# A change to a kernel

A Trainium2 kernel in raw Bass. Each change is traced through the code before it is run; then its result is given, and at the end why.

## The inputs

From the reference program:

~~~python
kernel_name = 'mk_conv_preact_d1_conv_nchw192_ee3bb5'
~~~

The reference program's inputs, by name, type and shape:

~~~text
x: float32 [8, 192, 128, 128]
L0_conv_Wi: float32 [64, 192]
L0_conv_bi: float32 [64]
L0_conv_W_ih: float32 [192, 64]
L0_conv_W_hh: float32 [192, 64]
L0_conv_b_ih: float32 [192]
L0_conv_b_hh: float32 [192]
L0_conv_Wo: float32 [192, 64]
L0_conv_bo: float32 [192]
~~~

## The kernel

This version passes the check below. Parts that the changes do not touch are left out, as marked.

~~~python
import concourse.bass as bass
from concourse import mybir
from contextlib import ExitStack
def gru_scan_2d_kernel(nc: bass.Bass, x, wi_t, bi, w_ih_t, w_hh_t, b_ih, b_hh, wo_t, bo,
                       avg_part, sel_low, sel_high_a, sel_high_b, out):
    fp32 = mybir.dt.float32
    ALU = mybir.AluOpType
    ACT = mybir.ActivationFunctionType
    B, C, HH, WW = x.shape
    D = wi_t.shape[1]
    P = 128
    EPS = 1e-5
    PX = HH * WW
    PAIRS = B // 2
    T = WW
    N2 = 2 * HH
    HALF = WW // 2
    TILE = 512
    ROWS = TILE // WW
    TILES = PX // TILE
    XW = 3 * TILE
    BW = 16
    NB = WW // BW
    CLOW = P
    CHIGH = C - CLOW
    SPART = C * PX // P
    CHUNK = 768
    CPI = SPART // CHUNK
    CHUNKS = 2 * CPI
    BNF = CHUNK // 2
    NSTAT = 2 * CPI
    N_WEIGHT_LOADS = 6 + 2 * (7 + 3 * 4)
    WSLOTS = 9
    SXS = 6
    XPS = 3
    XFS = 3
    HSLOTS = 10
    BLOCKS = TILES // 2
    TSLOTS = 16
    EDGE = 32
    assert 2 * CHUNKS == T and CHIGH == D == 64 and HH == WW == P
    x_px = x.rearrange("b c h w -> b c (h w)")
    out_px = out.rearrange("b c h w -> b c (h w)")
    x_flat = x.rearrange("b c h w -> b (c h w)").rearrange("b (p m) -> b p m", p=P)
    seq_next = nc.dram_tensor("seq_next", [P, NB, HH, BW], fp32).ap()
    ident_dram = nc.dram_tensor("ident_dram", [D, D], fp32).ap()
    hsum_last = [nc.dram_tensor(f"hsum_last{i}", [P, NB, HH, BW], fp32).ap() for i in range(2)]
    S_GROUPS, S_MEANS, S_CHANNELS, S_ROOT, S_BIAS = (64, 65), 66, 67, 68, 69
    EXTRA_STATS = (16, 28, 40, 52)
    stats_at = {}
    for t in range(2, CHUNKS):
        for place in range(3 if t in EXTRA_STATS else 2):
            stats_at[t, place] = (len(stats_at) // 2, len(stats_at) % 2)
    assert len(stats_at) == 2 * CHUNKS
    PROJECT_FROM = 71
    project_at = {PROJECT_FROM + 7 * m // 4: m for m in range(TILES)}
    project_ends = {t if t + 1 in project_at else t + 1: m for t, m in project_at.items()}
    project_tile = [j if k == 0 else TILES - 1 - j for j in reversed(range(TILES // 2)) for k in range(2)]
    UNITS = 3 * TILES
    finish_tile_of = [j if k == 0 else TILES - 1 - j for j in range(TILES // 2) for k in range(2)]
    FIRST_UNIT_AT = 6
    ACT_UNITS_UNTIL = 69
    unit_at = {t: t - FIRST_UNIT_AT for t in range(FIRST_UNIT_AT, ACT_UNITS_UNTIL)}
    N_ACT = len(unit_at)
    N_DVE = UNITS - N_ACT
    crowded = [t for t in project_at][2::3]
    for t in range(PROJECT_FROM, T):
        if len(unit_at) < UNITS and (t not in project_at or t in crowded):
            unit_at[t] = len(unit_at)
    assert len(unit_at) == UNITS and max(project_ends) < T and max(unit_at) + 2 < T and N_ACT % 3 == 0
    last_unit_at = {t: t - FIRST_UNIT_AT for t in range(FIRST_UNIT_AT, FIRST_UNIT_AT + UNITS)}
    def units_of(g):
        return last_unit_at if g + 1 == PAIRS else unit_at
    def act_units(g):
        return UNITS if g + 1 == PAIRS else N_ACT
    x_back_at, hsum_back_at, out_at = [], [], []
    for g in range(PAIRS):
        unit_step = {u: t for t, u in units_of(g).items()}
        x_back_at.append({unit_step[3 * n] - 4: n for n in range(TILES)})
        hsum_back_at.append({unit_step[6 * q] - 5: q for q in range(TILES // 2)})
        out_at.append({unit_step[3 * n + 2] + 1: n for n in range(TILES)})
    x_next_at = {t - 4: m for t, m in project_at.items()}
    seq_out_at = {t + 1: m // 2 for t, m in project_ends.items() if m % 2 == 1}
    SQUARES = (64, 32, 16, 0)
# ... lines 85 to 89 left out
    def square_pieces(k):
        p = SQUARES[k]
        q = SQUARES[k - 1] if k else HH
        pieces = [(slice(p // BW, q // BW), slice(p, HH))]
        if k:
            pieces.append((slice(q // BW, NB), slice(p, q)))
        return pieces
    BORDER = [(slice(1, NB), slice(8, 16)), (slice(0, 1), slice(16, HH)), (slice(0, 1), slice(0, 16)),
              (slice(1, NB), slice(0, 8))]
    BORDER_STEPS = [(120, 124), (T, 120), (T, T), (T, T)]
    FIRST_BORDER_AT = 125
    clear_at = {}
    for k, at in ((0, 101), (1, 117), (2, 124)):
# ... lines 103 to 107 left out
    CLEARS = len(clear_at) + len(BORDER)
# ... lines 109 to 112 left out
    DUOS = BLOCKS // 2
    duos = [[tuple(order[2 * n:2 * n + 2]) for n in range(DUOS)] for order in block_order]
    assert [second_home[j] for j in block_order[1][:7]] == list(range(WSLOTS, WSLOTS + 7))
    FIRST_CLEARS = [(DUOS, 7 * XW, NB * HH * BW), (DUOS + 1, 0, 2 * XW), (DUOS + 2, 2 * XW, 4 * XW),
                    (DUOS + 3, 4 * XW, 6 * XW), (DUOS + 4, 6 * XW, 7 * XW)]
    SX_FREE_AT = DUOS + 5
    ctx = ExitStack()
    with ctx:
        def sb(name, shape, dt=fp32):
            return ctx.enter_context(nc.sbuf_tensor(name, shape, dt))
        def sem(name):
            return ctx.enter_context(nc.semaphore(name))
# ... lines 125 to 162 left out
        same = [[first_rstd_w[:, (2 * k + m) * P:(2 * k + m + 1) * P] for m in range(2)] for k in range(2)]
# ... lines 164 to 172 left out
        at = (XPS + XFS) * XW
# ... lines 174 to 181 left out
        at = (XPS + XFS) * XW
        xe += [work[:, at + s * XW:at + (s + 1) * XW].rearrange("p (k n) -> p k n", k=3) for s in range(2)]
        xe += [seq[:, 0, EDGE:HH, :].rearrange("p r w -> p (r w)").rearrange("p (k n) -> p k n", k=3)]
        XE_XF = XPS + NB - 1
        XE_HS = XE_XF + XFS
# ... lines 187 to 198 left out
        bank = [ctx.enter_context(nc.psum_tensor(f"bank{i}", [P, TILE], fp32)) for i in range(8)]
# ... lines 200 to 208 left out
        w_loaded = sem("w_loaded")
        w_zeroed = sem("w_zeroed")
        w_ready = sem("w_ready")
        block_loaded = [sem(f"block_loaded{i}") for i in range(WSLOTS + HSLOTS)]
        block_counted = sem("block_counted")
        first_dve = sem("first_dve")
        first_pe = sem("first_pe")
        first_root = sem("first_root")
        same_made = sem("same_made")
        same_ready = sem("same_ready")
        duo_crossing = sem("duo_crossing")
        duo_projected = sem("duo_projected")
        seq_by_act = sem("seq_by_act")
        seq_by_dve = sem("seq_by_dve")
        sx_loaded = [sem(f"sx_loaded{i}") for i in range(SXS)]
        sx_used = sem("sx_used")
        xp_loaded = [sem(f"xp_loaded{i}") for i in range(XPS)]
        xp_used = sem("xp_used")
        high_ready = sem("high_ready")
        straight_ready = sem("straight_ready")
        staged = sem("staged")
        stage_stored = [sem(f"stage_stored{i}") for i in range(2)]
        seq_fetched = [sem(f"seq_fetched{i}") for i in range(3)]
        border_fetched = [sem(f"border_fetched{i}") for i in range(4)]
        hsum_dumped = [sem(f"hsum_dumped{i}") for i in range(3)]
        border_dumped = [sem(f"border_dumped{i}") for i in range(4)]
        hsum_cleared = sem("hsum_cleared")
        hs_loaded = [sem(f"hs_loaded{i}") for i in range(2)]
        xf_loaded = [sem(f"xf_loaded{i}") for i in range(XFS)]
        xf_stored = [sem(f"xf_stored{i}") for i in range(XFS)]
        unit_ready = sem("unit_ready")
        unit_begun = sem("unit_begun")
        ident_zeroed = sem("ident_zeroed")
        ident_written = sem("ident_written")
        ident_loaded = sem("ident_loaded")
        unit_added = sem("unit_added")
        unit_finished = sem("unit_finished")
# ... lines 246 to 267 left out
        NSD = 16
        NSP = 3
        NFD = 15
        NFP = 3
        ACT_PARTS = (4, 2)
        DVE_PARTS = (0, 2)
        def first_parts(per, n):
            return per[0] * min(n, DUOS) + per[1] * max(n - DUOS, 0)
        def state_before(g, t):
            return (T + 1) * g + t + 1
        def units_by_act(g, u):
            return N_ACT * (g - 1) + min(u, act_units(g))
        def units_by_dve(g, u):
            return N_DVE * (g - 1) + max(u - act_units(g), 0)
# ... lines 282 to 294 left out
        def as_pair(buf, c):
            return buf.rearrange("p (s d) -> p s d", d=2) if c == 0 else buf.rearrange("p (d b w) -> p d b w", d=2, b=NB)
        def rows_of(i):
            first = ROWS * i
            if first < HALF:
                return slice(2 * first, 2 * (first + ROWS) - 1, 2)
            top = 2 * (T - 1 - first) + 1
            low = top - 2 * ROWS
            return slice(top, low if low >= 0 else None, -2)
        def rows_among_eight(i):
            return slice(0, 2 * ROWS - 1, 2) if ROWS * i < HALF else slice(2 * ROWS - 1, None, -2)
        def eight_rows(q):
            return slice(2 * ROWS * q, 2 * ROWS * (q + 1))
        def columns(rows, side):
            v = rows.rearrange("p b r (w s) -> p r b w s", s=2)
            return v[:, :, :, :, 0] if side == 0 else v[:, :, ::-1, ::-1, 1]
        def natural(ps, side):
            return ps.rearrange("p (r s b w) -> p r s b w", r=ROWS, s=2, b=NB)[:, :, side]
        def blocked(ps, side):
            return ps.rearrange("p (b r w s) -> p r b w s", b=NB, r=ROWS, s=2)[:, :, :, :, side]
        def half(tile, side):
            rows = tile.rearrange("p (r w) -> p r w", r=ROWS)
            rows = rows[:, :, 0:HALF] if side == 0 else rows[:, :, WW - 1:HALF - 1:-1]
            return rows.rearrange("p r (b w) -> p r b w", b=NB)
        LOW = slice(0, D)
        HIGH = slice(D, P)
        HALVES = (LOW, HIGH)
        def image_lanes(g, a, n):
            return (LOW, HIGH)[a], (LOW, HIGH)[1 - a if 3 * n < act_units(g) else a]
        def unit_bias(u):
            return bo_high[:, 0:1] if u % 3 == 2 else bo_unit[:, u % 3:u % 3 + 1]
        def first_out(k, a, lower):
            lanes = HALVES[lower if a == 0 else 1 - lower]
            ps = first_ps[2 * (k % 3) + a][lanes, :]
            return lanes, ps.rearrange("p (b r w) -> p b r w", b=NB, r=ROWS)
        def first_rows(image, n, a, lower):
            return rows_of(duos[image][n][a] + (TILES // 2) * lower)
        block = ctx.enter_context(nc.Block())
        @block.sync
        def _(sp):
            def load_x(tile, pair, i, loaded):
                px = slice(i * TILE, (i + 1) * TILE)
                images = slice(2 * pair, 2 * pair + 2)
                sp.dma_start(tile[:, 0:2, :], x_px[images, 0:CLOW, px].rearrange("b c n -> c b n")).then_inc(loaded, 16)
                for k in range(2):
                    sp.dma_start(tile[k * D:(k + 1) * D, 2, :], x_px[2 * pair + k, CLOW:C, px]).then_inc(loaded, 16)
            def load_chunk(pair, n):
                k = CHUNKS * (pair - 1) + n
                if n >= SXS:
                    sp.wait_ge(sx_used, k - SXS + 1)
                elif pair == 1:
                    sp.wait_ge(duo_projected, SX_FREE_AT)
                else:
                    sp.wait_ge(xp_used, TILES * (pair - 1))
                src = x_flat[2 * pair + n % 2, :, n // 2 * CHUNK:(n // 2 + 1) * CHUNK]
                sp.dma_start(sx[:, k % SXS, :], src).then_inc(sx_loaded[k % SXS], 16)
            def load_next_x(pair, m):
                k = TILES * (pair - 1) + m
                if m < XPS:
                    sp.wait_ge(sx_used, CHUNKS * pair)
                else:
                    sp.wait_ge(xp_used, k - XPS + 1)
                load_x(xp[:, k % XPS], pair, project_tile[m], xp_loaded[k % XPS])
            def store_seq(pair, q):
                k = TILES // 2 * (pair - 1) + q
                sp.wait_ge(staged, 2 * (k + 1))
                rows = eight_rows(TILES // 2 - 1 - q)
                sp.dma_start(seq_next[:, :, rows, :], stage[:, k % 2]).then_inc(stage_stored[k % 2], 16)
            def fetch_seq(g, k):
                for c in range(2):
                    sp.wait_ge(x_z_ready[c], T * g + grown_at[k] + 1)
                stored = TILES // 2 * g + TILES // 2 - SQUARES[k] // (2 * ROWS)
                for a in range(2):
                    sp.wait_ge(stage_stored[a], 16 * ((stored + 1 - a) // 2))
                for blocks, rows in square_pieces(k):
                    sp.dma_start(seq[:, blocks, rows, :], seq_next[:, blocks, rows, :]).then_inc(seq_fetched[k], 16)
            def dump_hsum(g, k):
                for c in range(2):
                    sp.wait_ge(h_added[c], T * g + grown_at[k] + 1)
                for blocks, rows in square_pieces(k):
                    sp.dma_start(hsum_last[g % 2][:, blocks, rows, :], hsum[:, blocks, rows, :])\
                      .then_inc(hsum_dumped[k], 16)
            def fetch_border(g, i):
                for c in range(2):
                    sp.wait_ge(x_z_ready[c], T * g + BORDER_STEPS[i][c])
                stored = TILES // 2 * (g + 1) - (i == 0)
                for a in range(2):
                    sp.wait_ge(stage_stored[a], 16 * ((stored + 1 - a) // 2))
                blocks, rows = BORDER[i]
                sp.dma_start(seq[:, blocks, rows, :], seq_next[:, blocks, rows, :]).then_inc(border_fetched[i], 16)
            def dump_border(g, i):
                for c in range(2):
                    sp.wait_ge(h_added[c], T * g + BORDER_STEPS[i][c])
                blocks, rows = BORDER[i]
                sp.dma_start(hsum_last[g % 2][:, blocks, rows, :], hsum[:, blocks, rows, :])\
                  .then_inc(border_dumped[i], 16)
            def load_hsum(g, q):
                k = TILES // 2 * (g - 1) + q
                if q == 0:
                    for a in range(3):
                        sp.wait_ge(hsum_dumped[a], 16 * len(square_pieces(a)) * g)
                    for i in range(4):
                        sp.wait_ge(border_dumped[i], 16 * g)
                if k >= 2:
                    sp.wait_ge(unit_ready, 6 * (k - 1))
                sp.dma_start(hs[:, k % 2], hsum_last[(g - 1) % 2][:, :, eight_rows(q), :]).then_inc(hs_loaded[k % 2], 16)
            def load_x_again(g, n):
                k = TILES * (g - 1) + n
                if k >= XFS:
                    sp.wait_ge(xf_stored[k % XFS], 32 * (k // XFS))
                i = finish_tile_of[n]
                px = slice(i * TILE, (i + 1) * TILE)
                for a in range(2):
                    src = x_px[2 * (g - 1) + a, :, px].rearrange("(k c) n -> c k n", k=3)
                    sp.dma_start(xf[image_lanes(g, a, n)[1], k % XFS], src).then_inc(xf_loaded[k % XFS], 16)
            def store_out(g, n):
                k = TILES * (g - 1) + n
                s = k % XFS
                sp.wait_ge(unit_added, units_by_act(g, 3 * (n + 1)))
                if units_by_dve(g, 3 * (n + 1)):
                    sp.wait_ge(unit_finished, units_by_dve(g, 3 * (n + 1)))
                i = finish_tile_of[n]
                px = slice(i * TILE, (i + 1) * TILE)
                for a in range(2):
                    dst = out_px[2 * (g - 1) + a, :, px].rearrange("(k c) n -> c k n", k=3)
                    sp.dma_start(dst, xf[image_lanes(g, a, n)[0], s]).then_inc(xf_stored[s], 16)
            def load_last(i):
# ... lines 422 to 424 left out
                elif s < XPS:
                    sp.wait_ge(xp_used, TILES * (PAIRS - 1))
                elif s < XE_XF:
                    for c in range(2):
# ... lines 429 to 495 left out
        def _(pool):
# ... lines 497 to 502 left out
            def inverse_root(g):
                pool.wait_ge(half_ready, 1)
                pool.wait_ge(stat_dve, NSD * (g - 1) + 6)
                pool.tensor_tensor(sm[:, 5, :], sm[:, 0, :], minus_half[:, :], ALU.pow).then_inc(stat_root, 1)
            def clear(blocks, rows):
                pool.memset(hsum[:, blocks, rows, :], 0.0).then_inc(hsum_cleared, 1)
            def clear_border(g, i):
                pool.wait_ge(border_dumped[i], 16 * g)
                clear(*BORDER[i])
            def make_v(g, t, c):
                pool.wait_ge(z_ready[c], T * g + t + 1)
                pool.tensor_tensor(v[:, c, :], z[:, c, :], h[:, c, (t + 1) % 2, :], ALU.mult).then_inc(v_ready[c], 1)
            def add_h(g, t, c):
                pool.wait_ge(h_ready[c], state_before(g, t + 1))
                if T * g + t + c > 0:
                    pool.wait_ge(h_added[1 - c], T * g + t + c)
                px = pair_of(hsum, c, t)
                pool.tensor_tensor(px, px, as_pair(h[:, c, t % 2, :], c), ALU.add).then_inc(h_added[c], 1)
# ... lines 521 to 527 left out
            for g in range(PAIRS):
# ... lines 529 to 535 left out
                if g > 0:
                    for i in (0, 2, 3):
                        clear_border(g, i)
                pool.wait_ge(hsum_cleared, len(FIRST_CLEARS) + CLEARS * g)
                add_h(g, 0, 0)
                make_v(g, 2, 1)
# ... lines 542 to 550 left out
                for t in range(4, T):
# ... lines 552 to 557 left out
                    if g + 1 < PAIRS and t in clear_at:
                        k, blocks, rows = clear_at[t]
                        pool.wait_ge(hsum_dumped[k], 16 * len(square_pieces(k)) * (g + 1))
                        clear(blocks, rows)
        @block.scalar
        def _(act):
            act.wait_ge(w_zeroed, 1)
            def load(dst, src):
                act.dma_start(dst, src).then_inc(w_loaded, 16)
# ... lines 567 to 600 left out
            def project_first():
                for image in range(2):
                    act.wait_ge(first_dve, NFD * (image + 1))
                    for n in range(DUOS):
                        act.wait_ge(duo_projected, DUOS * image + n + 1)
                        for a in range(2 if image == 0 else 1):
                            for lower in range(2):
                                lanes, ps = first_out(DUOS * image + n, a, lower)
                                act.activation(seq[HALVES[1 - image], :, first_rows(image, n, a, lower), :], ps,
                                               ACT.Identity, bias=bseq_first[lanes, image:image + 1])\
                                   .then_inc(seq_by_act, 1)
            def project_next(pair, m):
                k = TILES * (pair - 1) + m
                s = k // 2 % 2
                act.wait_ge(xp_used, k + 1)
                if m % 2 == 0 and k >= 4:
                    act.wait_ge(stage_stored[s], 16 * (k // 4))
# ... lines 618 to 630 left out
            def add_bias(g, u):
                k = TILES * (g - 1) + u // 3
                act.wait_ge(unit_ready, UNITS * (g - 1) + u + 1)
                act.activation(xf[:, k % XFS, u % 3, :], unit_ps[:, :], ACT.Identity, bias=unit_bias(u))\
                   .then_inc(unit_added, 1)
            def gate_r(g, t, c):
                act.wait_ge(pre_r[c], T * g + t + 1)
                act.activation(r[:, c, :], rx_ps[c][:, 0:N2], ACT.Sigmoid, bias=brz[:, 0:1]).then_inc(r_ready[c], 1)
            def gate_z(g, t, c):
                act.wait_ge(pre_z[c], T * g + t + 1)
                act.activation(z[:, c, :], z_ps[c][:, 0:N2], ACT.Sigmoid, bias=brz[:, 1:2]).then_inc(z_ready[c], 1)
            def gate_n(g, t, c):
                act.wait_ge(t2_ready[c], T * g + t + 1)
                act.activation(hn_ps[c][:, 0:N2], r[:, c, :], ACT.Tanh, bias=bih[:, 2:3]).then_inc(n_ready[c], 1)
            def scan(g):
                for t in range(T):
                    gate_r(g, t, 0)
                    gate_z(g, t, 0)
                    gate_r(g, t, 1)
                    gate_n(g, t, 0)
                    gate_z(g, t, 1)
                    gate_n(g, t, 1)
                    if g > 0 and t in units_of(g) and units_of(g)[t] < act_units(g):
                        add_bias(g, units_of(g)[t])
                    if g + 1 < PAIRS and t in project_ends:
                        project_next(g + 1, project_ends[t])
            def store_last(i):
                s = i % TSLOTS
                act.wait_ge(x_finished, i + 1)
                px = slice(i * TILE, (i + 1) * TILE)
                images = slice(2 * (PAIRS - 1), 2 * PAIRS)
                act.dma_start(out_px[images, 0:CLOW, px].rearrange("b c n -> c b n"), xe[s][:, 0:2, :])\
                   .then_inc(xe_stored[s], 16)
                for k in range(2):
                    act.dma_start(out_px[2 * (PAIRS - 1) + k, CLOW:C, px], xe[s][k * D:(k + 1) * D, 2, :])\
                       .then_inc(xe_stored[s], 16)
# ... lines 667 to 675 left out
        def _(pe):
            pe.wait_ge(w_loaded, 16 * N_WEIGHT_LOADS)
            def group_means(g):
                pe.wait_ge(stat_dve, NSD * (g - 1) + 2)
                pe.matmul(stat_ps[:, 0:2], s_avg[:, :], mv[:, :, 0], start=True, stop=True).then_inc(stat_pe, 1)
            def channel_stats(g):
                pe.wait_ge(stat_dve, NSD * (g - 1) + 5)
                pe.matmul(stat_ps[:, 8:10], s_low[:, :], mv[:, 0, :], start=True, stop=True)
                pe.matmul(stat_ps[:, 10:12], s_low[:, :], mv[:, 1, :], start=True, stop=True)
                pe.matmul(stat_ps[:, 12:14], s_ha[:, :], mv[:, 0, :], start=True, stop=False)
                pe.matmul(stat_ps[:, 12:14], s_hb[:, :], mv[:, 1, :], start=False, stop=True).then_inc(stat_pe, 1)
            def mean_bias(g):
                pe.wait_ge(stat_dve, NSD * (g - 1) + 12)
                pe.matmul(stat_ps[:, 16:17], wi_high[:, :], sm[:, 8, 2:3], start=True, stop=False,
                          skip_group_check=True)
                pe.matmul(stat_ps[HIGH, 16:17], wi_low[:, :], sm[:, 8, 0:1], start=False, stop=True,
                          skip_group_check=True)
                pe.matmul(stat_ps[LOW, 16:17], wi_low[:, :], sm[:, 8, 1:2], start=False, stop=True,
                          skip_group_check=True).then_inc(stat_pe, 1)
            def make_same():
                pe.wait_ge(w_ready, 5)
                sel = (s_low[:, :], sel_both)
                for k in range(2):
                    for m in range(2):
                        at_col = (2 * k + m) * P
                        last = pe.matmul(same_ps[:, at_col:at_col + P], sel[k], sel[m], start=True, stop=True,
                                         skip_group_check=True)
                last.then_inc(same_made, 1)
            def first_group_means(image, of, to):
                pe.wait_ge(same_ready, 2)
                pe.wait_ge(first_dve, NFD * image + (2 if of == 0 else 5))
                for m in range(2):
                    for k in range(2):
                        last = pe.matmul(stat_ps[:, to + m:to + m + 1], same[k][m], mv[:, k, of:of + 1], start=k == 0,
                                         stop=k == 1, skip_group_check=True)
                last.then_inc(first_pe, 1)
            def first_mean_bias(image):
                pe.wait_ge(first_dve, NFD * image + 12)
                for k in range(2):
                    to = stat_ps[HALVES[k], 16:17]
                    pe.matmul(to, wi_low[:, :], sm[:, 8, 0:1], start=True, stop=False, skip_group_check=True)
                for k in range(2):
                    to = stat_ps[HALVES[k], 16:17]
                    last = pe.matmul(to, wi_high[HALVES[k], HALVES[1 - k]], sm[HALVES[k], 8, 1:2], start=False,
                                     stop=True, skip_group_check=True)
                last.then_inc(first_pe, 1)
            def first_phase(image, n, phase):
                k = DUOS * image + n
                tile = [home[block_home[image][j]] for j in duos[image][n]]
                if phase == 0 and k >= 3:
                    pe.wait_ge(seq_by_act, first_parts(ACT_PARTS, k - 2))
                    if first_parts(DVE_PARTS, k - 2):
                        pe.wait_ge(seq_by_dve, first_parts(DVE_PARTS, k - 2))
                if phase == 2:
                    pe.wait_ge(duo_crossing, k + 1)
                for side in range(2):
                    for a in range(2):
                        for lower in range(2):
                            out_lanes = HALVES[lower if a == 0 else 1 - lower]
                            if phase == 1:
                                lanes = HALVES[lower]
                                weights, px = w_high[image][lanes, HALVES[1 - lower]], tile[a][lanes, 2, :]
                            else:
                                lanes = HALVES[lower if phase == 0 else 1 - lower]
                                weights, px = w_low[image][lanes, :], tile[a][lanes, lower, :]
                            ps = first_ps[2 * (k % 3) + a][out_lanes, :]
                            last = pe.matmul(blocked(ps, side), weights, half(px, side),
                                             start=phase == 0 and side == 0, stop=phase == 2, skip_group_check=True)
                if phase == 1:
                    last.then_inc(duo_crossing, 1)
                if phase == 2:
                    last.then_inc(duo_projected, 1)
            def project_first(image):
                pe.wait_ge(first_dve, NFD * image + 14)
                first_phase(image, 0, 0)
                first_phase(image, 0, 1)
                for n in range(DUOS):
                    if n + 1 < DUOS:
                        first_phase(image, n + 1, 0)
                    first_phase(image, n, 2)
                    if n + 1 < DUOS:
                        first_phase(image, n + 1, 1)
            def project_high(pair, m, side):
                k = TILES * (pair - 1) + m
                tile = xp[:, k % XPS, 2, :]
                if side == 0:
                    pe.wait_ge(stat_dve, NSD * pair)
                    pe.wait_ge(xp_loaded[k % XPS], 48 * (k // XPS + 1))
                    if k > 0:
                        pe.wait_ge(staged, k)
                pe.matmul(blocked(next_ps[HIGH], side), wc[LOW, HIGH], half(tile[LOW], side), start=side == 0,
                          stop=False, skip_group_check=True)
                last = pe.matmul(blocked(next_ps[LOW], side), wc[HIGH, LOW], half(tile[HIGH], side), start=side == 0,
                                 stop=False, skip_group_check=True)
                if side == 1:
                    last.then_inc(high_ready, 1)
            def project_straight(pair, m, side):
                k = TILES * (pair - 1) + m
                if side == 0:
                    pe.wait_ge(high_ready, k + 1)
                pe.matmul(blocked(next_ps[HIGH], side), wa[HIGH, :], half(xp[HIGH, k % XPS, 0, :], side), start=False,
                          stop=False, skip_group_check=True)
                last = pe.matmul(blocked(next_ps[LOW], side), wb[LOW, :], half(xp[LOW, k % XPS, 1, :], side),
                                 start=False, stop=False, skip_group_check=True)
                if side == 1:
                    last.then_inc(straight_ready, 1)
            def project_crossed(pair, m, side):
                k = TILES * (pair - 1) + m
                if side == 0:
                    pe.wait_ge(straight_ready, k + 1)
                pe.matmul(blocked(next_ps[HIGH], side), wa[LOW, :], half(xp[LOW, k % XPS, 0, :], side), start=False,
                          stop=True, skip_group_check=True)
                last = pe.matmul(blocked(next_ps[LOW], side), wb[HIGH, :], half(xp[HIGH, k % XPS, 1, :], side),
                                 start=False, stop=True, skip_group_check=True)
                if side == 1:
                    last.then_inc(xp_used, 1)
            def unit_begins(g, u):
                k = TILES // 2 * (g - 1) + u // 6
                pe.wait_ge(hs_loaded[k % 2], 16 * (k // 2 + 1))
                if units_by_act(g, u):
                    pe.wait_ge(unit_added, units_by_act(g, u))
                if units_by_dve(g, u):
                    pe.wait_ge(unit_finished, units_by_dve(g, u))
            def sums(g, u, side):
                k = TILES // 2 * (g - 1) + u // 6
                return columns(hs[:, k % 2, :, rows_among_eight(finish_tile_of[u // 3]), :], side)
            def unit_x_half(g, u, side):
                if side == 0:
                    unit_begins(g, u)
                px = unit_x(g, u, side)
                pe.matmul(natural(unit_ps[HIGH], side), ident[LOW, :], px[LOW], start=side == 0, stop=False,
                          skip_group_check=True)
                last = pe.matmul(natural(unit_ps[LOW], side), ident[HIGH, :], px[HIGH], start=side == 0,
                                 stop=False, skip_group_check=True)
                if side == 1:
                    last.then_inc(unit_begun, 1)
            def unit_half(g, u, side):
                first = u >= act_units(g)
                if side == 0:
                    if first:
                        unit_begins(g, u)
                    else:
                        pe.wait_ge(unit_begun, units_by_act(g, u) + 1)
                px = sums(g, u, side)
                weights = (wo_c, wo_c) if u % 3 == 2 else (wo_a, wo_b)
                pe.matmul(natural(unit_ps[LOW], side), weights[0][LOW, HIGH if u % 3 == 1 else LOW], px[LOW],
                          start=first and side == 0, stop=True, skip_group_check=True)
                last = pe.matmul(natural(unit_ps[HIGH], side), weights[1][HIGH, LOW if u % 3 == 0 else HIGH], px[HIGH],
                                 start=first and side == 0, stop=True, skip_group_check=True)
                if side == 1:
                    last.then_inc(unit_ready, 1)
            def unit_x(g, u, side):
                k = TILES * (g - 1) + u // 3
                pe.wait_ge(xf_loaded[k % XFS], 32 * (k // XFS + 1))
                return natural(xf[:, k % XFS, u % 3, :], side)
            def x_part(g, ps, gate, c, t, start):
                px = as_pair(seq_first[:, c, t, :], c) if g > 0 and t < 2 else pair_of(seq, c, t)
                pe.matmul(as_pair(ps[LOW, :], c), wx[HIGH, gate, :], px[HIGH], start=start, stop=False,
                          skip_group_check=True)
                return pe.matmul(as_pair(ps[HIGH, :], c), wx[LOW, gate, :], px[LOW], start=start, stop=False,
                                 skip_group_check=True)
            def x_z(g, t, c):
                if T * g + t > 0:
                    pe.wait_ge(z_ready[c], T * g + t)
                x_part(g, z_ps[c][:, 0:N2], 1, c, t, True).then_inc(x_z_ready[c], 1)
            def x_r(g, t, c):
                if T * g + t > 0:
                    pe.wait_ge(t2_ready[c], T * g + t)
                x_part(g, rx_ps[c][:, 0:N2], 0, c, t, True)
            def x_n(g, t, c):
                x_part(g, rx_ps[c][:, N2:2 * N2], 2, c, t, False).then_inc(x_rn_ready[c], 1)
            def h_part(ps, gate, t, c, start):
                state = h[:, c, (t + 1) % 2, :]
                pe.matmul(ps[LOW, 0:N2], wh[LOW, gate, :], state[LOW], start=start, stop=True, skip_group_check=True)
                return pe.matmul(ps[HIGH, 0:N2], wh[HIGH, gate, :], state[HIGH], start=start, stop=True,
                                 skip_group_check=True)
            def h_r(g, t, c):
                pe.wait_ge(h_ready[c], state_before(g, t))
                pe.wait_ge(x_rn_ready[c], T * g + t + 1)
                h_part(rx_ps[c], 0, t, c, False).then_inc(pre_r[c], 1)
            def h_n(g, t, c):
                h_part(hn_ps[c], 2, t, c, True).then_inc(pre_n[c], 1)
            def h_z(g, t, c):
                pe.wait_ge(x_z_ready[c], T * g + t + 1)
                h_part(z_ps[c], 1, t, c, False).then_inc(pre_z[c], 1)
            def scan(g):
                if g == 0:
                    pe.wait_ge(seq_by_act, first_parts(ACT_PARTS, 2 * DUOS))
                    pe.wait_ge(seq_by_dve, first_parts(DVE_PARTS, 2 * DUOS))
                    pe.wait_ge(ident_loaded, 32)
                else:
                    pe.wait_ge(staged, TILES * g)
                x_r(g, 0, 0)
                x_n(g, 0, 0)
                x_z(g, 0, 0)
                for t in range(T):
                    u = units_of(g)[t] if g > 0 and t in units_of(g) else None
                    m = project_at[t] if g + 1 < PAIRS and t in project_at else None
                    ends = project_ends[t] if g + 1 < PAIRS and t in project_ends and m is None else None
                    beside_state = u is not None and u < act_units(g)
                    beside_input = u is not None and m is None
                    h_r(g, t, 0)
                    x_r(g, t, 1)
                    h_n(g, t, 0)
                    x_n(g, t, 1)
                    h_z(g, t, 0)
                    x_z(g, t, 1)
                    h_r(g, t, 1)
                    if m is not None:
                        project_high(g + 1, m, 0)
                    if ends is not None:
                        project_crossed(g + 1, ends, 0)
                    if beside_state:
                        unit_x_half(g, u, 0)
                    h_n(g, t, 1)
                    if m is not None:
                        project_high(g + 1, m, 1)
                    if ends is not None:
                        project_crossed(g + 1, ends, 1)
                    if beside_state:
                        unit_x_half(g, u, 1)
                    if g > 0 and t + 1 in first_read:
                        k = first_read[t + 1]
                        pe.wait_ge(seq_fetched[k], 16 * len(square_pieces(k)) * g)
                    if g > 0 and t + 1 == 2:
                        pe.wait_ge(seq_fetched[2], 16 * len(square_pieces(2)) * g)
                        for i in range(4):
                            pe.wait_ge(border_fetched[i], 16 * g)
                    if t + 1 < T:
                        x_r(g, t + 1, 0)
                    h_z(g, t, 1)
                    if t + 1 < T:
                        x_n(g, t + 1, 0)
                    if m is not None:
                        project_straight(g + 1, m, 0)
                    if beside_input:
                        unit_half(g, u, 0)
                    if t + 1 < T:
                        x_z(g, t + 1, 0)
                    if m is not None:
                        project_straight(g + 1, m, 1)
                    if beside_input:
                        unit_half(g, u, 1)
                    if u is not None and not beside_input:
                        for side in range(2):
                            unit_half(g, u, side)
                    if m is not None and t in project_ends:
                        for side in range(2):
                            project_crossed(g + 1, m, side)
                    if g + 1 < PAIRS:
                        if t == S_MEANS:
                            group_means(g + 1)
                        if t == S_CHANNELS:
                            channel_stats(g + 1)
                        if t == S_BIAS:
                            mean_bias(g + 1)
            def finish_last():
                for c in range(2):
                    pe.wait_ge(h_added[c], T * PAIRS)
                for i in range(TILES):
                    s = i % 2
                    if i >= 2:
                        pe.wait_ge(x_finished, i - 1)
                    for side in range(2):
                        px = columns(hsum[:, :, rows_of(i), :], side)
                        for to in (LOW, HIGH):
                            pe.matmul(natural(fin_ps[s][0][to], side), wo_a[HALVES[0], to], px[HALVES[0]],
                                      start=side == 0, stop=True, skip_group_check=True)
                            pe.matmul(natural(fin_ps[s][1][to], side), wo_b[HALVES[1], to], px[HALVES[1]],
                                      start=side == 0, stop=True, skip_group_check=True)
                    for side in range(2):
                        px = columns(hsum[:, :, rows_of(i), :], side)
                        for lanes in (LOW, HIGH):
                            last = pe.matmul(natural(fin_ps[s][2][lanes], side), wo_c[lanes, lanes], px[lanes],
                                             start=side == 0, stop=True, skip_group_check=True)
                    last.then_inc(fin_ready, 1)
            make_same()
            for image in range(2):
# ... lines 954 to 961 left out
        def _(dve):
            def weights_prepared():
                dve.wait_ge(w_loaded, 16 * N_WEIGHT_LOADS)
                dve.tensor_tensor(brz[:, 0:2], bih[:, 0:2], bhh[:, 0:2], ALU.add).then_inc(w_ready, 1)
                dve.tensor_scalar(wo_a[:, :], wo_a[:, :], 0.25, None, ALU.mult).then_inc(w_ready, 1)
                dve.tensor_scalar(wo_b[:, :], wo_b[:, :], 0.25, None, ALU.mult).then_inc(w_ready, 1)
                dve.tensor_scalar(wo_c[:, :], wo_c[:, :], 0.25, None, ALU.mult).then_inc(w_ready, 1)
                dve.tensor_tensor(sel_both, s_ha[:, :], s_hb[:, :], ALU.add).then_inc(w_ready, 1)
                dve.wait_ge(same_made, 1)
                for k, share in ((0, 2.0 / 3.0), (1, 1.0 / 3.0)):
                    dve.tensor_scalar(first_rstd_w[:, 2 * k * P:2 * (k + 1) * P],
                                      same_ps[:, 2 * k * P:2 * (k + 1) * P], share, None, ALU.mult)\
                       .then_inc(same_ready, 1)
            def half_chunk_stats(pair, n, k):
                c = CHUNKS * (pair - 1) + n
                if k == 0:
                    dve.wait_ge(sx_loaded[c % SXS], 16 * (c // SXS + 1))
                to = 12 * (n // 2) + 6 * k
                ins = dve.bn_stats(bn[:, n % 2, to:to + 6], sx[:, c % SXS, k * BNF:(k + 1) * BNF])
                if k == 1:
                    ins.then_inc(sx_used, 1)
            def make_t1(g, t, c):
                k = T * g + t
                dve.wait_ge(r_ready[c], k + 1)
                dve.wait_ge(pre_n[c], k + 1)
                dve.scalar_tensor_tensor(out=r[:, c, :], in0=hn_ps[c][:, 0:N2], scalar=bhh[:, 2:3], in1=r[:, c, :],
                                         op0=ALU.add, op1=ALU.mult).then_inc(t1_ready[c], 1)
            def make_t2(g, t, c):
                dve.wait_ge(t1_ready[c], T * g + t + 1)
                dve.tensor_tensor(r[:, c, :], rx_ps[c][:, N2:2 * N2], r[:, c, :], ALU.add).then_inc(t2_ready[c], 1)
            def make_u(g, t, c):
                dve.wait_ge(n_ready[c], T * g + t + 1)
                dve.scalar_tensor_tensor(out=hn_ps[c][:, N2:2 * N2], in0=z[:, c, :], scalar=1.0, in1=hn_ps[c][:, 0:N2],
                                         op0=ALU.subtract, op1=ALU.mult).then_inc(u_ready[c], 1)
            def make_h(g, t, c):
                k = T * g + t
                dve.wait_ge(u_ready[c], k + 1)
                dve.wait_ge(v_ready[c], k + 1)
                if k >= 2:
                    dve.wait_ge(h_added[c], k - 1)
                dve.tensor_tensor(h[:, c, t % 2, :], v[:, c, :], hn_ps[c][:, N2:2 * N2], ALU.subtract)\
                   .then_inc(h_ready[c], 1)
# ... lines 1004 to 1047 left out
            def stat_done(g, k):
                dve.wait_ge(stat_dve, NSD * (g - 1) + k)
            def stats_of_groups(g, a):
                dve.wait_ge(sx_used, CHUNKS * g)
                dve.bn_aggr(mv[:, a, :], bn[:, a, :]).then_inc(stat_dve, 1)
            def mean_gap(g):
                stat_done(g, 2)
                dve.wait_ge(stat_pe, NSP * (g - 1) + 1)
                dve.tensor_tensor(sm[:, 2, 0:2], mv[:, :, 0], stat_ps[:, 0:2], ALU.subtract).then_inc(stat_dve, 1)
            def mean_gap_squared(g):
                stat_done(g, 3)
                dve.tensor_tensor(sm[:, 3, 0:2], sm[:, 2, 0:2], sm[:, 2, 0:2], ALU.mult).then_inc(stat_dve, 1)
            def part_variance(g):
                stat_done(g, 4)
                dve.tensor_tensor(mv[:, :, 1], mv[:, :, 1], sm[:, 3, 0:2], ALU.add).then_inc(stat_dve, 1)
            def channel_variance(g):
                dve.wait_ge(stat_pe, NSP * (g - 1) + 2)
                chan = stat_ps[:, 8:14].rearrange("p (i k) -> p i k", k=2)
                dve.tensor_scalar(sm[:, 0, :], chan[:, :, 1], EPS, None, ALU.add).then_inc(stat_dve, 1)
                dve.tensor_copy(sm[:, 4, :], chan[:, :, 0]).then_inc(stat_dve, 1)
            def root_squared(g):
                dve.wait_ge(stat_root, g)
                dve.tensor_tensor(sm[:, 6, :], sm[:, 5, :], sm[:, 5, :], ALU.mult).then_inc(stat_dve, 1)
            def root_times_variance(g):
                stat_done(g, 8)
                dve.tensor_tensor(sm[:, 7, :], sm[:, 6, :], sm[:, 0, :], ALU.mult).then_inc(stat_dve, 1)
            def root_correction(g):
                stat_done(g, 9)
                dve.tensor_scalar(sm[:, 10, :], sm[:, 7, :], -0.5, 1.5, ALU.mult, ALU.add).then_inc(stat_dve, 1)
            def root_corrected(g):
                stat_done(g, 10)
                dve.tensor_tensor(sm[:, 11, :], sm[:, 5, :], sm[:, 10, :], ALU.mult).then_inc(stat_dve, 1)
            def mean_offset(g):
                stat_done(g, 11)
                dve.scalar_tensor_tensor(out=sm[:, 8, :], in0=sm[:, 4, :], scalar=-1.0, in1=sm[:, 11, :],
                                         op0=ALU.mult, op1=ALU.mult).then_inc(stat_dve, 1)
            def scaled_weight(g, i):
                stat_done(g, 11)
                w, plain = ((wa, wi_low), (wb, wi_low), (wc, wi_high))[i]
                dve.tensor_scalar(w[:, :], plain[:, :], sm[:, 11, i:i + 1], None, ALU.mult).then_inc(stat_dve, 1)
            def seq_bias(g):
                dve.wait_ge(stat_pe, NSP * (g - 1) + 3)
                dve.tensor_tensor(bseq[:, :], stat_ps[:, 16:17], bi2[:, :], ALU.add).then_inc(stat_dve, 1)
# ... lines 1091 to 1111 left out
            def finish_last():
                for i in range(TILES):
                    s = i % TSLOTS
                    dve.wait_ge(fin_ready, i + 1)
                    dve.wait_ge(xe_loaded[s], 48 * (i // TSLOTS + 1))
                    for k in range(3):
                        ins = dve.scalar_tensor_tensor(
                            out=xe[s][:, k, :], in0=fin_ps[i % 2][k][:, :],
                            scalar=(bo_low if k < 2 else bo_high)[:, 0:1], in1=xe[s][:, k, :],
                            op0=ALU.add, op1=ALU.add)
                    ins.then_inc(x_finished, 1)
            def count_block(image, j):
                s = block_home[image][j]
                uses = 2 if image == 1 and s in first_home else 1
                dve.wait_ge(block_loaded[s], 48 * uses)
                for k in range(3):
                    to = 6 * (2 * j + k) if k < 2 else 6 * (TILES + j)
                    ins = dve.bn_stats(bn[:, image, to:to + 6], home[s][:, k, :])
                ins.then_inc(block_counted, 1)
            def first_done(image, k):
                dve.wait_ge(first_dve, NFD * image + k)
            def first_statistics(image):
# ... lines 1134 to 1144 left out
                dve.wait_ge(first_pe, NFP * image + 2)
                dve.tensor_scalar(sm[:, 0, 0:2], stat_ps[:, 2:4], EPS, None, ALU.add).then_inc(first_dve, 1)
                dve.tensor_copy(sm[:, 4, 0:2], stat_ps[:, 0:2]).then_inc(first_dve, 1)
                dve.wait_ge(first_root, image + 1)
# ... lines 1149 to 1158 left out
                dve.tensor_scalar(w_low[image][:, :], wi_low[:, :], sm[:, 11, 0:1], None, ALU.mult)\
                   .then_inc(first_dve, 1)
                dve.tensor_scalar(w_high[image], wi_high[:, :], sm[:, 11, 1:2], None, ALU.mult).then_inc(first_dve, 1)
                dve.wait_ge(first_pe, NFP * image + 3)
                dve.tensor_tensor(bseq_first[:, image:image + 1], stat_ps[:, 16:17], bi2[:, :], ALU.add)\
                   .then_inc(first_dve, 1)
            def project_first():
                first_done(1, NFD)
                for n in range(DUOS):
                    dve.wait_ge(duo_projected, DUOS + n + 1)
                    for lower in range(2):
                        lanes, ps = first_out(DUOS + n, 1, lower)
                        dve.tensor_scalar(seq[HALVES[0], :, first_rows(1, n, 1, lower), :], ps,
                                          bseq_first[lanes, 1:2], None, ALU.add).then_inc(seq_by_dve, 1)
            for j in range(4):
                count_block(0, j)
# ... lines 1175 to 1185 left out
def kernel(x, L0_conv_Wi, L0_conv_bi, L0_conv_W_ih, L0_conv_W_hh, L0_conv_b_ih, L0_conv_b_hh, L0_conv_Wo, L0_conv_bo):
# ... lines 1187 to 1214 left out
    args = [nc.dram_tensor(name, a.shape, mybir.dt.from_np(a.dtype), kind="ExternalInput").ap()
            for name, a in arrays.items()]
    out = nc.dram_tensor("out", arrays["x"].shape, mybir.dt.float32, kind="ExternalOutput").ap()
# ... lines 1218 to 1220 left out
~~~

## The check

Each version is built for the chip and then run in the instruction-level simulator with its race detector on. The run must end, and the outputs must be finite and agree with the reference within bounds. A version can fail by a data race, a semaphore race, a deadlock, NaN or inf, wrong values, a read of memory that it has not written, or a refusal by the build. The simulator fills memory that was never written with NaN and refuses most reads of bytes that still belong to an earlier tile.

## Change 1, to the kernel above

~~~diff
--- before.py
+++ after.py
@@ -55,6 +55,7 @@
     PROJECT_FROM = 71
     project_at = {PROJECT_FROM + 7 * m // 4: m for m in range(TILES)}
     project_ends = {t if t + 1 in project_at else t + 1: m for t, m in project_at.items()}
+    whole_at = {t: m for t, m in project_at.items() if project_ends.get(t) == m}
     project_tile = [j if k == 0 else TILES - 1 - j for j in reversed(range(TILES // 2)) for k in range(2)]
     UNITS = 3 * TILES
     finish_tile_of = [j if k == 0 else TILES - 1 - j for j in range(TILES // 2) for k in range(2)]
@@ -224,7 +225,7 @@
         sx_used = sem("sx_used")
         xp_loaded = [sem(f"xp_loaded{i}") for i in range(XPS)]
         xp_used = sem("xp_used")
-        high_ready = sem("high_ready")
+        before_straight = sem("before_straight")
         straight_ready = sem("straight_ready")
         staged = sem("staged")
         stage_stored = [sem(f"stage_stored{i}") for i in range(2)]
@@ -755,6 +756,8 @@
                     first_phase(image, n, 2)
                     if n + 1 < DUOS:
                         first_phase(image, n + 1, 1)
+            def straight_before(pair, m):
+                return (pair - 1) * (TILES - len(whole_at)) + m - sum(of < m for of in whole_at.values())
             def project_high(pair, m, side):
                 k = TILES * (pair - 1) + m
                 tile = xp[:, k % XPS, 2, :]
@@ -767,28 +770,30 @@
                           stop=False, skip_group_check=True)
                 last = pe.matmul(blocked(next_ps[LOW], side), wc[HIGH, LOW], half(tile[HIGH], side), start=side == 0,
                                  stop=False, skip_group_check=True)
-                if side == 1:
-                    last.then_inc(high_ready, 1)
+                if side == 1 and m not in whole_at.values():
+                    last.then_inc(before_straight, 1)
             def project_straight(pair, m, side):
                 k = TILES * (pair - 1) + m
+                whole = m in whole_at.values()
                 if side == 0:
-                    pe.wait_ge(high_ready, k + 1)
+                    pe.wait_ge(before_straight, k + 1)
                 pe.matmul(blocked(next_ps[HIGH], side), wa[HIGH, :], half(xp[HIGH, k % XPS, 0, :], side), start=False,
-                          stop=False, skip_group_check=True)
+                          stop=whole, skip_group_check=True)
                 last = pe.matmul(blocked(next_ps[LOW], side), wb[LOW, :], half(xp[LOW, k % XPS, 1, :], side),
-                                 start=False, stop=False, skip_group_check=True)
+                                 start=False, stop=whole, skip_group_check=True)
                 if side == 1:
-                    last.then_inc(straight_ready, 1)
+                    last.then_inc(xp_used if whole else straight_ready, 1)
             def project_crossed(pair, m, side):
                 k = TILES * (pair - 1) + m
-                if side == 0:
-                    pe.wait_ge(straight_ready, k + 1)
+                whole = m in whole_at.values()
+                if side == 0 and not whole:
+                    pe.wait_ge(straight_ready, straight_before(pair, m) + 1)
                 pe.matmul(blocked(next_ps[HIGH], side), wa[LOW, :], half(xp[LOW, k % XPS, 0, :], side), start=False,
-                          stop=True, skip_group_check=True)
+                          stop=not whole, skip_group_check=True)
                 last = pe.matmul(blocked(next_ps[LOW], side), wb[HIGH, :], half(xp[HIGH, k % XPS, 1, :], side),
-                                 start=False, stop=True, skip_group_check=True)
+                                 start=False, stop=not whole, skip_group_check=True)
                 if side == 1:
-                    last.then_inc(xp_used, 1)
+                    last.then_inc(before_straight if whole else xp_used, 1)
             def unit_begins(g, u):
                 k = TILES // 2 * (g - 1) + u // 6
                 pe.wait_ge(hs_loaded[k % 2], 16 * (k // 2 + 1))
@@ -874,14 +879,21 @@
                     ends = project_ends[t] if g + 1 < PAIRS and t in project_ends and m is None else None
                     beside_state = u is not None and u < act_units(g)
                     beside_input = u is not None and m is None
+                    whole = m is not None and t in whole_at
+                    after_whole = g + 1 < PAIRS and t - 1 in whole_at
                     h_r(g, t, 0)
+                    if after_whole:
+                        x_z(g, t, 0)
                     x_r(g, t, 1)
                     h_n(g, t, 0)
                     x_n(g, t, 1)
                     h_z(g, t, 0)
-                    x_z(g, t, 1)
+                    if not after_whole:
+                        x_z(g, t, 1)
                     h_r(g, t, 1)
-                    if m is not None:
+                    if after_whole:
+                        x_z(g, t, 1)
+                    elif m is not None:
                         project_high(g + 1, m, 0)
                     if ends is not None:
                         project_crossed(g + 1, ends, 0)
@@ -889,7 +901,7 @@
                         unit_x_half(g, u, 0)
                     h_n(g, t, 1)
                     if m is not None:
-                        project_high(g + 1, m, 1)
+                        project_high(g + 1, m, 0 if after_whole else 1)
                     if ends is not None:
                         project_crossed(g + 1, ends, 1)
                     if beside_state:
@@ -901,27 +913,38 @@
                         pe.wait_ge(seq_fetched[2], 16 * len(square_pieces(2)) * g)
                         for i in range(4):
                             pe.wait_ge(border_fetched[i], 16 * g)
-                    if t + 1 < T:
+                    if whole:
+                        h_z(g, t, 1)
+                        project_crossed(g + 1, m, 0)
+                        project_crossed(g + 1, m, 1)
                         x_r(g, t + 1, 0)
-                    h_z(g, t, 1)
-                    if t + 1 < T:
-                        x_n(g, t + 1, 0)
+                    elif after_whole:
+                        h_z(g, t, 1)
+                        project_high(g + 1, m, 1)
+                        x_r(g, t + 1, 0)
+                    else:
+                        if t + 1 < T:
+                            x_r(g, t + 1, 0)
+                        h_z(g, t, 1)
+                        if t + 1 < T:
+                            x_n(g, t + 1, 0)
                     if m is not None:
                         project_straight(g + 1, m, 0)
                     if beside_input:
                         unit_half(g, u, 0)
-                    if t + 1 < T:
+                    if whole or after_whole:
+                        x_n(g, t + 1, 0)
+                    elif t + 1 < T:
                         x_z(g, t + 1, 0)
                     if m is not None:
                         project_straight(g + 1, m, 1)
                     if beside_input:
                         unit_half(g, u, 1)
+                    if after_whole:
+                        x_z(g, t + 1, 0)
                     if u is not None and not beside_input:
                         for side in range(2):
                             unit_half(g, u, side)
-                    if m is not None and t in project_ends:
-                        for side in range(2):
-                            project_crossed(g + 1, m, side)
                     if g + 1 < PAIRS:
                         if t == S_MEANS:
                             group_means(g + 1)
~~~

### Trace

1. The hunks, in order.
   - `whole_at` is a new dict of the steps where a tile begins and ends in the same step.
   - `high_ready` becomes `before_straight`.
   - `straight_before` counts the non-whole tiles before `m`.
   - `project_high` side 1 increments `before_straight` only for non-whole tiles.
   - `project_straight` waits on `before_straight` and increments `xp_used` (whole) or `straight_ready`; its stop flag follows.
   - `project_crossed` drops its wait when whole and increments `before_straight` or `xp_used`.
   - In `scan`, the step after a whole tile moves `x_z` for both chains and shifts `project_high`. The whole step puts crossed before straight. The old tail block for crossed goes.
   - Banks touched: `next_ps`, `z_ps[c]`, `rx_ps[c]`.

2. Which tiles are whole? TILES = 16384/512 = 32, and `project_at` gives steps 71, 72, 74, 76, 78, 79, 81, 83, ... So m=4j is at 71+7j, 4j+1 at 72+7j, 4j+2 at 74+7j and 4j+3 at 76+7j. `project_ends` gives 71+7j, 73+7j, 75+7j and 77+7j. `whole_at` is therefore {71+7j: 4j} for j=0..7, eight tiles, the last at step 120. The last tile, m=31, starts at 125 and ends at 126.

3. Does the removed tail block leave a tile without its crossed part? It ran when `m is not None and t in project_ends`. A key of `project_ends` that is t+1 is not in `project_at`, so the block ran exactly for whole tiles. The new `if whole:` calls crossed sides 0 and 1. Each other tile still ends through `ends`, as `project_ends[73]` = 1 shows.

4. Count of `before_straight`. For m=0, `project_high` gives nothing, crossed side 1 gives 1, and straight waits for k+1 = 1. For m=1 (step 72), high side 1 gives 2 and straight waits for 2. For m=4, high gives nothing, crossed gives 5, and straight waits for 5. For m=31, high gives 32 and straight waits for 32. A pair gives 32, so pair 2 with k=32 waits for 33, given by its own crossed. Every increment is issued before its wait.

5. Count of `straight_ready`. m=1: 1-1 = 0, wait 1, and its straight is the first increment. m=3: 3-1 = 2, wait 3. m=5: 5-2 = 3, wait 4, the fourth non-whole tile. m=31: 31-8 = 23, wait 24. The next pair starts from 24. The counts match.

6. Count of `xp_used`. m=0 increments in straight at 71, m=1 in crossed at 73, m=3 in crossed at 77, m=4 in straight at 78. The order is m, and each is one per tile. Could two increments swap? The next tile's first `project_high` waits `staged, k`, which ACT reaches only after `act.wait_ge(xp_used, k + 1)`, so the increments form a chain. The lines of `project_next` that increment `staged` are left out; its wait is printed.

7. Row tiles in `next_ps`. High writes HIGH from LOW lanes and LOW from HIGH lanes. Crossed does the same (`wa[LOW]`→HIGH, `wb[HIGH]`→LOW). Straight writes HIGH from HIGH and LOW from LOW. The Trainium skill's PSUM page says that two different row tiles must not write one bank and quadrant together. Is crossed without a wait after high exposed? For each output half the two use the same row tile, so there is no switch of row tile. The switch is crossed to straight, and `pe.wait_ge(before_straight, k + 1)` guards it. The increment sits on the last LOW matmul while the HIGH one was issued earlier; the TensorE page says matmuls complete in program order, so that covers both. The switch from straight back to the next high goes through `xp_used`, ACT and `staged`. Closed.

8. Accumulation. High side 0 has start=True and clears the bits of the quadrants in that bank. Side 1 has other columns (`s` index), start=False and clear bits, so it overwrites. Crossed then straight both add. The sum has the same three products in another order. Stop is now True on both straight sides, which come last.

9. Operand readiness for early crossed: `xp_loaded` is waited to 48 in high side 0, all three DMAs of the slot, and `stat_dve` to NSD*pair covers `wa` and `wb`. The slot is released by `xp_used` on the last straight matmul, after high and crossed. Closed.

10. Scan calls around 71 and 72, each needed once. In step 71, after `h_n(71,1)` and high side 1: `h_z(71,1)`, crossed 0 and 1, `x_r(72,0)`, straight 0, `x_n(72,0)`, straight 1. There is no `x_z(72,0)` here, because the `elif` is skipped. Step 72: `h_r(72,0)`, `x_z(72,0)`, `x_r(72,1)`, `h_n(72,0)`, `x_n(72,1)`, `h_z(72,0)`, `h_r(72,1)`, `x_z(72,1)`, `h_n(72,1)`, high 0, `h_z(72,1)`, high 1, `x_r(73,0)`, straight 0, `x_n(73,0)`, straight 1, `x_z(73,0)`. Step 73 is ordinary: its `x_z(73,1)` is in the usual place. Nothing is missing or doubled. Steps 120 and 121 follow the same pattern, and t+1 stays below 128.

11. Is any h matmul issued before its x part? `h_z(72,0)` waits `x_z_ready[0]` ≥ Tg+73, incremented by the earlier `x_z(72,0)`. `h_z(72,1)` follows `x_z(72,1)`. `h_r(72,0)` waits `x_rn_ready[0]`, incremented in step 71 by `x_n(72,0)`. No self-deadlock.

12. Waits of the moved `x_z`. `x_z(72,1)` waits `z_ready[1]` ≥ Tg+72, from `gate_z(71,1)`, which needs `h_z(71,1)`, issued in step 71. This wait also orders the overwrite of `z_ps[1]` after ACT's read. `x_z(73,0)` needs `gate_z(72,0)`, whose `h_z` is already issued. Closed.

13. `x_z_ready` also tells SP that `seq` has been read. Could it now fire before `x_r` or `x_n` of that step? For c=0, `x_r(72,0)` and `x_n(72,0)` are in step 71, before `x_z`; for c=1 both precede `x_z(72,1)`. In-order completion keeps the meaning, also for the border at 120 and 124. Closed.

14. Cycle with ACT. High side 0 in step 72 waits `staged` ≥ k. ACT gives it at the end of its step 71, needing `gate_n(71,1)` and `xp_used`; PE has issued `h_n(71,1)`, `h_z(71,1)` and straight side 1 by then. In crowded whole steps (m=8, 20), `unit_half` comes after straight, while crossed moved ahead of it, so ACT is released sooner.

15. Parts of `add_x` and `project_next` are left out; the order and counts they can see through `xp_used` and `staged` are unchanged. The riskiest new access is straight following crossed in the same bank and quadrants from other rows; `pe.wait_ge(before_straight, k + 1)` closes it. The forecast is that the version passes.

Verdict before the run: it passes the check (chance of passing: 91 in 100).

### Result

The version passed the check. It also gave the right result on a Trainium2 chip.

## Why change 1 passed

A near version failed with a data race:

~~~text
PsumBankConflict: PSUM bank conflict (core 0): PE WRITE(bank6) and the earlier PE WRITE(bank6) both use PSUM bank 6, partitions 64-95, and nothing orders them: the earlier instruction is PE instruction #2155 and engine PE is only synchronized with PE instructions through #2154. PSUM collision: two Tensor Engine matmuls from different row tiles (stationary operands at SBUF partitions 0 and 64, tiling mode 64x64) write the same PSUM bank quadrant (partitions 64-127 and 64-127) without ordering. The PE array runs different row tiles of one tiling mode concurrently; on trn2 this is NRT error 1004 (PSUM_COLLISION) at 4 or more fp32 columns per matmul and silently wrong sums at 1-2 columns.
[cut]
~~~

From that version to this one (the hunks that bear on the fault; one other is left out):

~~~diff
--- before.py
+++ after.py
@@ -771,31 +771,28 @@
                 last = pe.matmul(blocked(next_ps[LOW], side), wc[HIGH, LOW], half(tile[HIGH], side), start=side == 0,
                                  stop=False, skip_group_check=True)
-                if m not in whole_at.values():
+                if side == 1 and m not in whole_at.values():
                     last.then_inc(before_straight, 1)
             def project_straight(pair, m, side):
                 k = TILES * (pair - 1) + m
                 whole = m in whole_at.values()
-                pe.wait_ge(before_straight, 2 * k + side + 1)
+                if side == 0:
+                    pe.wait_ge(before_straight, k + 1)
                 pe.matmul(blocked(next_ps[HIGH], side), wa[HIGH, :], half(xp[HIGH, k % XPS, 0, :], side), start=False,
                           stop=whole, skip_group_check=True)
                 last = pe.matmul(blocked(next_ps[LOW], side), wb[LOW, :], half(xp[LOW, k % XPS, 1, :], side),
                                  start=False, stop=whole, skip_group_check=True)
-                if not whole:
-                    last.then_inc(straight_ready, 1)
-                elif side == 1:
-                    last.then_inc(xp_used, 1)
+                if side == 1:
+                    last.then_inc(xp_used if whole else straight_ready, 1)
             def project_crossed(pair, m, side):
                 k = TILES * (pair - 1) + m
                 whole = m in whole_at.values()
-                if not whole:
-                    pe.wait_ge(straight_ready, straight_before(pair, m) + side + 1)
+                if side == 0 and not whole:
+                    pe.wait_ge(straight_ready, straight_before(pair, m) + 1)
                 pe.matmul(blocked(next_ps[HIGH], side), wa[LOW, :], half(xp[LOW, k % XPS, 0, :], side), start=False,
                           stop=not whole, skip_group_check=True)
                 last = pe.matmul(blocked(next_ps[LOW], side), wb[HIGH, :], half(xp[HIGH, k % XPS, 1, :], side),
                                  start=False, stop=not whole, skip_group_check=True)
-                if whole:
-                    last.then_inc(before_straight, 1)
-                elif side == 1:
-                    last.then_inc(xp_used, 1)
+                if side == 1:
+                    last.then_inc(before_straight if whole else xp_used, 1)
             def unit_begins(g, u):
                 k = TILES // 2 * (g - 1) + u // 6
~~~

The place most easily broken is the switch of row tile inside `next_ps`. Crossed writes HIGH from LOW lanes; straight writes HIGH from HIGH lanes, in the same bank. In a whole step, crossed 0, crossed 1, `x_r` and straight 0 are issued in that order. The passing code increments `before_straight` only under `if side == 1`, on the last matmul, and straight side 0 waits `k + 1`. TensorE matmuls complete in program order (skill page), so that wait covers all four crossed matmuls.

The near version incremented on both sides and waited `2 * k + side + 1`. Straight side 0 was then released by crossed side 0 while crossed side 1 was unordered. The message fits: synchronized through #2154 (likely the last matmul of side 0), unordered against #2155 (likely the HIGH matmul of side 1), with stationary operands at partitions 0 and 64 and bank 6. It names no calls; the high-to-straight switch of other tiles had the same hole. Their straight-to-crossed switch did not: before crossed, `h_r` of chain 1 waits `x_rn_ready[1]` from an `x_n` issued after straight side 1. That bank 6 is `next_ps` is also likely, since its definition is left out.

The deciding rule, given by both the PSUM page and the message, is that two row tiles of one tiling mode may not write one bank and quadrant unordered. Different columns for the two sides do not help. The near version on a chip: not run.

The trace in hindsight. The forecast was right. Step 7 decided it: it found the row-tile switch, put the increment on the last LOW matmul and named the wait. It did not say that the increment must be that of side 1, nor spell out the `straight_ready` guard of the other tiles, whose counts step 5 checks. Recounted: 8 whole tiles, 32 increments of `before_straight` and 24 of `straight_ready` a pair, crowded whole tiles 8 and 20.



Steps 6, 7 and 14 lean on `project_next` incrementing `staged` in left-out lines. The pass supports that reliance and the moved `x_z` order of steps 10 to 13; the chip gave the right result too.

To carry over. When matmuls from two row tiles of one tiling mode alternate in one PSUM bank and quadrant, check that the wait at each switch covers the last matmul issued from the other row tile, every side included, not just the side with matching columns.
